# A change to a kernel

A Trainium2 kernel in raw Bass. Each change is traced through the code before it is run; then its result is given, and at the end why.

## The inputs

From the reference program:

~~~python
kernel_name = 'mk_flamingo_gated_d2_seqx_r2_b2eea4'
~~~

The reference program's inputs, by name, type and shape:

~~~text
x: float32 [16, 256, 512]
ctx_1024: float32 [16, 256, 512]
mask_Bx1xS2_fk0: float32 [16, 1, 256]
g_xattn: float32 [2]
g_ffn: float32 [2]
L0_xattn_Wq: float32 [512, 512]
L0_xattn_bq: float32 [512]
L0_xattn_Wk: float32 [512, 512]
L0_xattn_bk: float32 [512]
L0_xattn_Wv: float32 [512, 512]
L0_xattn_bv: float32 [512]
L0_xattn_Wo: float32 [512, 512]
L0_xattn_bo: float32 [512]
L0_ffn_controller: float32 [512, 16, 4]
L0_ffn_f1: float32 [512, 16, 4, 64]
L0_ffn_f2: float32 [16, 4, 64, 512]
L0_ffn_bias: float32 [16, 4, 64]
L1_ffn_ln_g: float32 [512]
L1_ffn_ln_b: float32 [512]
L1_ffn_w1: float32 [2048, 512]
L1_ffn_w2: float32 [512, 2048]
~~~

## The kernel

This version passes the check below. Parts that the changes do not touch are left out, as marked.

~~~python
from collections import defaultdict
from contextlib import ExitStack, contextmanager, nullcontext
import numpy as np
import concourse.bass as bass
from concourse import mybir
F32 = mybir.dt.float32
F32R = mybir.dt.float32r
BF16 = mybir.dt.bfloat16
I32 = mybir.dt.int32
ALU = mybir.AluOpType
ACT = mybir.ActivationFunctionType
AX = mybir.AxisListType
P = 128
B, S, D = 16, 256, 512
# ... lines 15 to 17 left out
TILES = B * NT
C = D // P
HC = P // DK
NE, ES, EF = 16, 4, 64
SL = NE * ES
GR = P // NE
# ... lines 24 to 26 left out
class Count:
    def __init__(self, eng, aside=None):
        self.eng, self.aside, self.n, self.marks, self.i, self.per = eng, aside, defaultdict(int), {}, None, {}
# ... lines 30 to 32 left out
    def next(self, sem, k=1):
        self.n[sem] += k
        return self.value(sem, self.n[sem])
# ... lines 36 to 47 left out
    def reuse(self, sem, depth=1, k=1):
        before = self.n[sem] - (depth - 1) * k
        self.n[sem] += k
        return self.value(sem, before) if before >= k else None
    def apart(self):
        self.eng.sem_inc(self.aside, 1)
    def loop(self, lo, hi, body):
        before = dict(self.n)
# ... lines 56 to 58 left out
        after = dict(self.n)
        self.per = {sem: v - before.get(sem, 0) for sem, v in after.items()}
        with self.eng.Fori(1, hi - lo) as i:
            self.i = i
            body(i + lo)
        for sem, per in self.per.items():
            assert self.n[sem] - after[sem] == per, "the peeled step and the loop's body differ"
            self.n[sem] += per * (hi - lo - 2)
        self.marks = {k: (sem, n + self.per.get(sem, 0) * (hi - lo - 2)) for k, (sem, n) in self.marks.items()}
        self.i, self.per = None, {}
@contextmanager
def semaphores(nc, prefix, names):
    sems = {n: nc.alloc_semaphore(prefix + n) for n in names}
    yield sems
# ... lines 73 to 78 stand in the diff
def radix_four():
    top, sign = 0x7F7FFFFF, 1 << 31
    rows = [[1 << 30, top, top, 0, sign | (top - 1)]]
    for r in range(1, ROUNDS):
        low = BITS - 1 - 2 * r
        rows.append([1 << low, 2 << low, 3 << low, 0, sign | ((2 << low) - 1)])
    return rows
def shape_constants():
    p = np.arange(P)
    g8 = np.arange(G)
    h16 = np.arange(H)
    f = np.float32
    tok = np.arange(NT)[None, :] * P + p[:, None]
    return {
        "c_ident": np.eye(P, dtype=f),
        "c_headmask": np.repeat((p[:, None] // DK == np.arange(HC)[None]).astype(f), G, axis=1),
        "c_gmask": np.where(STRIDE * g8[None, None, :] < tok[:, :, None], 0, NEG).astype(f).reshape(P, NT * G),
        "c_rowmask": (p[:, None] % STRIDE != 0).astype(f),
        "c_vmask": (np.arange(D)[None, :] // DK == p[:, None] // G).astype(f),
        "c_rmask": np.where((np.arange(S)[None, :] >= STRIDE * (p[:, None] % G)) | (np.arange(S)[None, :] % STRIDE == 0), 0, NEG).astype(f),
        "c_tie": np.tile(np.linspace(0.0, 1e-06, NE, dtype=f), (P, GR)),
# ... lines 100 to 105 stand in the diff
    xt = x.rearrange("b (t p) d -> b p t d", p=P)
    ct = ctx.rearrange("b (t p) d -> b p t d", p=P)
    with ExitStack() as es:
        sbt = lambda n, s, d=F32: es.enter_context(nc.sbuf_tensor("p1_" + n, s, d))
        W = {w: (sbt(f"W{w}h", [P, C, D], F32R), sbt(f"W{w}l", [P, C, D], F32R)) for w in "qkvo"}
        ident = sbt("ident", [P, P])
        identb = sbt("identb", [P, P], BF16)
        headmask = sbt("headmask", [P, HC, G])
        gmask = sbt("gmask", [P, NT, G])
# ... lines 115 to 124 left out
        half = lambda w, k: shared[w][:, k * NT * D:(k + 1) * NT * D].rearrange("p (t d) -> p t d", t=NT)
        stage = {w: shared[w][:, :].rearrange("p (c n) -> p c n", c=C) for w in "kvqo"}
        bo_s, gx_s = sbt("bo", [P, D]), sbt("gx", [P, 1])
        consts = [
# ... lines 129 to 145 left out
        qT, kT, prod = sbt("qT", [P, C, S]), sbt("kT", [P, C, S]), sbt("prod", [P, C, S])
# ... lines 147 to 172 left out
        ps = lambda n: es.enter_context(nc.psum_tensor("p1_" + n, [P, 512], F32))
# ... lines 174 to 183 left out
        block = es.enter_context(nc.Block())
        full = dict(F=True, M=True, T=True, L=True)
# ... lines 186 to 198 left out
        def _(sp):
# ... lines 200 to 202 left out
            def load(b, par):
                if (used := n.reuse(s["norm1"], 2, NT)) is not None:
                    sp.wait_ge(s["norm1"], used)
                    n.apart()
                if (used := n.reuse(s["xb_done"], 2)) is not None:
                    sp.wait_ge(s["xb_done"], used)
                    n.apart()
                sp.dma_start(xin[par][:, :, :], xt[b]).then_inc(s[f"x_in{par}"], 16)
                if (used := n.reuse(s["ctx_high"], 2, NT)) is not None:
                    sp.wait_ge(s["ctx_high"], used)
                    n.apart()
                sp.dma_start(cin[par][:, :, :], ct[b]).then_inc(s[f"c_in{par}"], 16)
# ... lines 215 to 220 left out
            def step(b, par, F, M, T, L):
# ... lines 222 to 246 left out
        def _(pe):
            n = Count(pe, s["aside_pe"])
            def turn(dst, src, idt=None):
                return pe.transpose(dst, src, (idt if idt is not None else ident)[0:src.shape[0], 0:src.shape[0]])
# ... lines 251 to 676 left out
def phase2a(nc, xparts, perm, gmask, f1, bias, f2, K, inter_d, w1, w2, asum):
    RING, WN = 4, 2
    WL = B // WN
    with ExitStack() as es:
        sbt = lambda n, s, d=F32: es.enter_context(nc.sbuf_tensor("p2_" + n, s, d))
# ... lines 682 to 688 left out
        ident = sbt("ident", [P, P])
        bias_r, biasT = sbt("bias_r", [SL // 2, P]), sbt("biasT", [P, SL // 2])
        wabs = [sbt(f"wabs{i}", [P, WN, D]) for i in range(2)]
        ps = lambda n: es.enter_context(nc.psum_tensor("p2_" + n, [P, 512], F32))
# ... lines 693 to 699 left out
        block = es.enter_context(nc.Block())
# ... lines 701 to 708 left out
        bank = lambda n, a: (pairs[(n - TAIL) % 4] if n >= TAIL else blay)[a]
# ... lines 710 to 749 left out
        def _(pool):
            for q in range(STEPS):
                sb, c = divmod(q, C)
                if q >= 2:
                    hidden_read(pool, q - 2)
                pool.dma_start(f1s[q % 2][:, :, :], f1v[c][:, sb * SB:(sb + 1) * SB, :]).then_inc(s[f"f1_in{q % 2}"], 16)
                for m in magnitudes_in(q + 1):
                    if m >= 2:
                        pool.wait_ge(s["abs_done"], WN * (m - 1))
                    pool.dma_start(wabs[m % 2][:, :, :], wv[m // WL][m % WL]).then_inc(s[f"abs_in{m % 2}"], 16)
# ... lines 760 to 920 left out
def phase2b3(nc, inter_d, perm, gmask, gf, x_mid, ctx, mask, gx, ln_g, ln_b, K, x3_d, hid, cand):
    XD, CD, AHEAD = 6, 5, 2
    with ExitStack() as es:
        sbt = lambda n, s, d=F32: es.enter_context(nc.sbuf_tensor("p3_" + n, s, d))
# ... lines 925 to 929 left out
        ident, identb = sbt("ident", [P, P]), sbt("identb", [P, P], BF16)
# ... lines 931 to 944 left out
        w1, w2, w5, w7 = [sbt(f"{n}", [P, NT]) for n in ("w1", "w2", "w5", "w7")]
        hh, ha = sbt("hh", [P, NT, D]), sbt("ha", [P, NT, D])
        ps = lambda n: es.enter_context(nc.psum_tensor("p3_" + n, [P, 512], F32))
        bo, bT, bO = [[ps(f"{n}{i}") for i in range(2)] for n in "sTO"]
        bS, bE = ps("S"), ps("E")
# ... lines 950 to 956 left out
        block = es.enter_context(nc.Block())
# ... lines 958 to 1302 left out
DF = 2048
FC = DF // P
IBITS = 17
WB = 4
TB = WB * P
NB = TILES // WB
OCT = 8
NC2 = NB * (TB // OCT) * 8
N1, N2 = B * S * D, B * S * DF
MAGIC = float(3 << 22)
QMAX, QMIN, QEPS = 127.0, -128.0, 1e-5
GELU_LOW = 0.1701
def quantile_ranks(n):
    at = np.float32(1.0 - 0.005) * np.float32(n - 1)
    low = float(np.floor(at))
    return int(n - low), int(n - np.ceil(at)), float(1 - (at - np.float32(low))), float(at - np.float32(low))
WQ = 4
WC = FC * D // WQ
GQ = WC // D
def ternary_turn(pe, bank, signs, halfid, g):
    for i in range(C):
        cols = slice((g * C + i) * P, (g * C + i + 1) * P)
        for k in range(2):
            mm = pe.matmul(bank[:, i * P:(i + 1) * P], signs[k][:, cols], halfid[:, :], start=(k == 0), stop=(k == 1))
    return mm
class Search:
    NAMES = "const_in asked told own aside flag_done".split()
    def __init__(self, nc, es, name, K, integers=False, sems=None, tot=None):
        sbt = lambda n, s, d=F32: es.enter_context(nc.sbuf_tensor(f"{name}_{n}", s, d))
        kind, self.nbits, self.join = (F32, IBITS, ALU.add) if integers else (I32, BITS, ALU.bitwise_or)
        self.cur, self.trial, self.keep = sbt("cur", [P, 1], kind), sbt("trial", [P, 1], kind), sbt("keep", [P, 1], I32)
        self.bits, self.K, self.table = sbt("bits", [P, self.nbits], kind), K, "c_ibits" if integers else "c_bits"
        self.cnt, self.least, self.least1 = sbt("cnt", [P, 1]), sbt("least", [P, 1]), sbt("least1", [1, 1])
        self.above, self.ones, self.ident = sbt("above", [P, 1]), sbt("ones", [P, P]), sbt("ident", [P, P])
        self.flag = sbt("flag", [P, 1], I32)
        self.tot = tot if tot is not None else es.enter_context(nc.psum_tensor(f"{name}_tot", [P, 512], F32))
# ... lines 1339 to 1341 left out
    def load(self, sp):
        sp.dma_start(self.bits[:, :], self.K[self.table]).then_inc(self.s["const_in"], 16)
        sp.dma_start(self.ident[:, :], self.K["c_ident"]).then_inc(self.s["const_in"], 16)
# ... lines 1345 to 1348 left out
        def step(i):
            extra(i)
            self.total(n, pe)
        n.loop(0, self.nbits, step)
    def find(self, dve, n, count, rank, unrolled=False):
        own = self.s["own"]
        dve.memset(self.cur[:, :], 0).then_inc(own, 1)
        dve.wait_ge(own, n.next(own))
        def step(i):
            dve.tensor_tensor(self.trial[:, :], self.cur[:, :], self.bits[:, bass.ds(i, 1)], self.join).then_inc(own, 1)
            dve.wait_ge(own, n.next(own))
            count(i, self.as_float(self.trial), ALU.is_ge)
            dve.wait_ge(self.s["told"], n.next(self.s["told"]))
            dve.tensor_scalar(self.keep[:, :], self.tot[:, 0:1], float(rank), None, ALU.is_ge).then_inc(own, 1)
            dve.wait_ge(own, n.next(own))
            n.apart()
            dve.copy_predicated(self.cur[:, :], self.keep[:, :], self.trial[:, :]).then_inc(own, 1)
            dve.wait_ge(own, n.next(own))
        if unrolled:
            for i in range(self.nbits):
                step(i)
        else:
            n.loop(0, self.nbits, step)
# ... lines 1372 to 1378 left out
        own = self.s["own"]
# ... lines 1380 to 1387 left out
        dve.tensor_reduce(self.least1[:, :], self.tot[0:1, 0:P], AX.X, ALU.min).then_inc(self.s["asked"], 1)
# ... lines 1389 to 1394 left out
        own = self.s["own"]
# ... lines 1396 to 1403 left out
def quantile1(nc, cand, hid, K, amax, w1, asum, w1T, gam, th, nth):
    rank, rank_above, low, high = quantile_ranks(N1)
    SIGN = {1 + i: i for i in range(2 * WQ)}
    TURN = {3 + 2 * k + i: (GQ * k + 2 * i, GQ * k + 2 * i + 1) for k in range(WQ) for i in range(2)}
    with ExitStack() as es:
        sw = es.enter_context(semaphores(nc, "qa_", [f"{q}_{n}" for q in ("q1", "q1s") for n in Search.NAMES] + """w_in quads_in trial_ready
            above_done act_counted counted4 told4 step4 consts halfid_done sums_full tsum_done gamma_done th_done signs_done turn_full turn_taken""".split()))
        fast, slow = Search(nc, es, "q1", K, sems=sw), Search(nc, es, "q1s", K, sems=sw)
        sbt = lambda n, s, d=F32: es.enter_context(nc.sbuf_tensor("q1_" + n, s, d))
        junk, junk2, junk_a, above = sbt("junk", [P, NC1]), sbt("junk2", [P, NC1]), sbt("junk_a", [P, NC1], BF16), sbt("over", [P, NC1])
        eighth, parts = sbt("eighth", [P, 1]), sbt("parts", [P, TILES // 2])
        quads, trial = sbt("quads", [P, ROUNDS * WAYS], I32), sbt("trial4", [P, WAYS], I32)
# ... lines 1416 to 1418 left out
        signs = [[sbt(f"signs{i}{k}", [P, WC], BF16) for k in range(2)] for i in range(2)]
        halfid = sbt("halfid", [P, P], BF16)
        ps = lambda n: es.enter_context(nc.psum_tensor("q1_" + n, [P, 512], F32))
        tot4, bsum, bturn = ps("tot4"), ps("sums"), [ps(f"turn{i}") for i in range(2)]
        block = es.enter_context(nc.Block())
        as_float = lambda a: a.bitcast(F32)
        @block.sync
        def _(sp):
            sp.dma_start(quads[:, :], K["c_quads"]).then_inc(sw["quads_in"], 16)
            fast.load(sp)
            sp.dma_start(W[:, :].rearrange("p (c k) -> p c k", c=FC), w1.rearrange("(c p) k -> p c k", p=P)).then_inc(sw["w_in"], 16)
            slow.load(sp)
        @block.scalar
        def _(act):
            def thresholds(w):
                act.activation(sink[:, :], bsum[:, w * B:(w + 1) * B], ACT.Copy, accum_out=tsum[:, w:w + 1]).then_inc(sw["tsum_done"], 1)
                act.wait_ge(sw["tsum_done"], w + 1)
                act.activation(gam[:, w:w + 1], tsum[:, w:w + 1], ACT.Identity, bias=eps[:, :], scale=1.0 / (DF * D)).then_inc(sw["gamma_done"], 1)
                act.wait_ge(sw["gamma_done"], w + 1)
                act.activation(th[:, w:w + 1], gam[:, w:w + 1], ACT.Copy, scale=0.5)
                act.activation(nth[:, w:w + 1], gam[:, w:w + 1], ACT.Copy, scale=-0.5).then_inc(sw["th_done"], 1)
            def sign(i):
                c, k = divmod(i, 2)
                if i == 0:
                    act.wait_ge(sw["w_in"], 16)
                    act.wait_ge(sw["th_done"], 2)
                if c >= 2 and k == 0:
                    act.wait_ge(sw["turn_full"], GQ * (c - 1))
                act.activation(signs[c % 2][k][:, :], W[:, c * WC:(c + 1) * WC], ACT.Sign, bias=(nth, th)[k][:, 0:1]).then_inc(sw["signs_done"], 1)
# ... lines 1448 to 1461 left out
        def _(pe):
# ... lines 1463 to 1491 left out
        def _(dve):
# ... lines 1493 to 1498 left out
            def count(i, trial, op):
                dve.tensor_scalar(junk[:, :], cand[:, :], trial, 0.0, op, ALU.add, accum_out=fast.cnt[:, :]).then_inc(fast.s["asked"], 1)
            def least_above(found):
                dve.tensor_scalar(junk[:, :], cand[:, :], found, 3e38, ALU.is_le, ALU.mult).then_inc(fast.s["own"], 1)
                dve.wait_ge(fast.s["own"], n.next(fast.s["own"]))
                dve.tensor_tensor(junk[:, :], junk[:, :], cand[:, :], ALU.max).then_inc(fast.s["own"], 1)
                dve.wait_ge(fast.s["own"], n.next(fast.s["own"]))
                dve.tensor_reduce(fast.least[:, :], junk[:, :], AX.X, ALU.min).then_inc(fast.s["asked"], 1)
# ... lines 1507 to 1509 left out
            for r in range(ROUNDS):
                dve.tensor_tensor(trial[:, :], fast.cur[:, :].broadcast_to([P, WAYS]), quads[:, r * WAYS:(r + 1) * WAYS], ALU.bitwise_or).then_inc(sw["trial_ready"], 1)
                dve.wait_ge(sw["trial_ready"], r + 1)
                for k, way in enumerate((0, 2)):
                    dve.tensor_scalar((junk, junk2)[k][:, :], cand[:, :], as_float(trial[:, way:way + 1]), 0.0, ALU.is_ge, ALU.add,
                                      accum_out=cnt4[:, way:way + 1]).then_inc(sw["counted4"], 1)
                if r == 0:
                    dve.wait_ge(fast.s["const_in"], n.next(fast.s["const_in"], 32))
                    dve.tensor_scalar(halfid[:, :], fast.ident[:, :], 0.5, None, ALU.mult).then_inc(sw["halfid_done"], 1)
                for g in TURN.get(r - 1, ()):
                    dve.wait_ge(sw["turn_full"], g + 1)
                    dve.tensor_scalar(w1T[:, :, g * P:(g + 1) * P], bturn[g % 2][:, :].rearrange("p (c k) -> p c k", c=C), MAGIC, MAGIC, ALU.add, ALU.subtract).then_inc(sw["turn_taken"], 1)
# ... lines 1522 to 1527 left out
            dve.tensor_reduce(eighth[:, :], cand[:, :].rearrange("p (k e) -> p k e", e=8)[:, :, 7], AX.X, ALU.max).then_inc(fast.s["own"], 1)
            dve.wait_ge(fast.s["own"], n.next(fast.s["own"]))
            dve.tensor_tensor(fast.cnt[:, :], eighth[:, :], fast.cur[:, :].bitcast(F32), ALU.is_ge).then_inc(fast.s["asked"], 1)
# ... lines 1531 to 1536 left out
            with dve.If(again > 0):
                m = Count(dve, slow.s["aside"])
                own = slow.s["own"]
                steps = TILES // 2
# ... lines 1541 to 1549 left out
                    dve.tensor_reduce(slow.cnt[:, :], parts[:, :], AX.X, ALU.add).then_inc(slow.s["asked"], 1)
                def least_of_all(found):
                    for k in range(steps):
                        magnitudes(k)
                        dve.tensor_scalar(junk2[:, :], junk[:, :], found, 3e38, ALU.is_le, ALU.mult).then_inc(own, 1)
                        dve.wait_ge(own, m.next(own))
                        dve.tensor_tensor(junk[:, :], junk[:, :], junk2[:, :], ALU.max).then_inc(own, 1)
                        dve.wait_ge(own, m.next(own))
                        dve.tensor_reduce(parts[:, k:k + 1], junk[:, :], AX.X, ALU.min).then_inc(own, 1)
                        dve.wait_ge(own, m.next(own))
                    dve.tensor_reduce(slow.least[:, :], parts[:, :], AX.X, ALU.min).then_inc(slow.s["asked"], 1)
                slow.find(dve, m, count_all, rank)
                slow.next_above(dve, m, count_all, least_of_all, rank_above)
                slow.finish(dve, m, amax, (low, high))
PAIR = 2 * P
HALF = FC // 2
NARROW = WB
NPAIR = TILES // 2
def z_product(pe, bank, w1T, qT, fc, first, tiles):
    for c in range(C):
        mm = pe.matmul(bank, w1T[:, c, fc * P:(fc + 1) * P], qT[:, bass.ds(first, tiles), c, :], start=(c == 0), stop=(c == C - 1))
    return mm
# ... lines 1572 to 1578 stand in the diff
    late = list(range(EARLY, NPAIR))
    after_gelu = {g: [late.pop(0) for _ in range(k)] for g, k in enumerate((2, 1, 1, 2, 1, 1, 2, 1))}
    assert not late
# ... lines 1582 to 1590 stand in the diff
        @block.sync
        def _(sp):
# ... lines 1593 to 1598 stand in the diff
                    turn(turns)
                    turns += 1
                j, t = divmod(n, WB)
                sp.wait_ge(s["gelu_done"], ready[n])
                sp.dma_start(g_d[:, j, t], Gs[j % R][:, t]).then_inc(s[f"spilled{j % R}"], 16)
            for i in range(R):
                sp.wait_ge(s[f"spilled{i}"], 16 * WB * len(range(i, NB, R)))
        @block.tensor
        def _(pe):
            for i, (n, tiles, f0, nf) in enumerate(groups):
                k = n // 2
                pe.wait_ge(s[f"turned{k % QB}"], 16 * (k // QB + 1))
# ... lines 1611 to 1621 stand in the diff
                    act.wait_ge(s[f"turned{k % QB}"], 16 * (k // QB))
                act.activation(q[k % QB][:, :, :], pair(k), ACT.Copy, bias=-MAGIC).then_inc(s["q_done"], 1)
            for k in range(EARLY):
                integers(k)
            act.wait_ge(s["scale_done"], 1)
            for i, (n, tiles, f0, nf) in enumerate(groups):
                j, t = divmod(n, WB)
                if j >= R:
                    if t == 0 and f0 == 0:
                        act.wait_ge(s[f"spilled{j % R}"], 16 * WB * (j // R))
                    act.wait_ge(s["max_done"], n - R * WB + tiles)
                elif j and t == 0 and f0 == 0:
                    act.wait_ge(s["q_done"], j * NPAIR // 2)
                act.wait_ge(s["z_full"], i + 1)
                if tiles == 1:
                    act.activation(Gs[j % R][:, t], bz[i % 2][:, :].rearrange("p (f n) -> p f n", f=nf), ACT.Gelu, scale=zs[:, 0:1]).then_inc(s["gelu_done"], 1)
                else:
                    act.activation(Gs[j % R][:, t:t + tiles, f0:f0 + nf, :], bz[i % 2][:, :].rearrange("p (f t n) -> p t f n", f=nf, t=tiles),
# ... lines 1640 to 1645 stand in the diff
            def own():
                dve.wait_ge(s["own"], n_.next(s["own"]))
            dve.reciprocal(full[:, :], amax[:, 0:1]).then_inc(s["own"], 1)
            own()
            dve.tensor_scalar(scale[:, :], full[:, :], QMAX, None, ALU.mult).then_inc(s["own"], 1)
            own()
            for k in range(NPAIR):
                dve.tensor_scalar(pair(k), pair(k), scale[:, :], MAGIC, ALU.mult, ALU.add).then_inc(s["rounded"], 1)
                dve.wait_ge(s["rounded"], k + 1)
                dve.tensor_scalar(pair(k), pair(k), MAGIC + QMAX, MAGIC + QMIN, ALU.min, ALU.max).then_inc(s["clipped"], 1)
                if k == 1:
# ... lines 1657 to 1662 stand in the diff
                for k in range(P // OCT):
# ... lines 1664 to 1757 stand in the diff
        self.zs, self.amax, self.gam, self.tg, self.g_d, self.x3_d, self.ov = zs, amax, gam, tg, g_d, x3_d, ov
        self.search = Search(nc, es, "q2s", K, sems=s, tot=bo)
        self.part = es.enter_context(nc.sbuf_tensor("q2s_part", [P, 1], F32))
        self.coef, self.scale = [es.enter_context(nc.sbuf_tensor("q2s_" + n, [P, 1], F32)) for n in ("coef", "scale")]
        self.g, self.mag, self.junk = rows[:, 0, :], rows[:, 1, :], rows[:, 2, :]
    def chunks_of(self, eng, i, body):
        with eng.Fori(0, NB) as j:
            with eng.Fori(0, FC) as fc:
                body(j, fc, i * (NB * FC) + j * FC + fc)
    def on_sync(self, sp):
# ... lines 1768 to 1770 left out
        for n in range(NB * WB):
            sp.dma_start(self.tile, self.g_d[:, n // WB, n % WB]).then_inc(s["r_in"], 16)
            sp.dma_start(self.y, self.x3_d[:, n, :]).then_inc(s["r_x"], 16)
# ... lines 1774 to 1797 left out
    def on_vector(self, dve):
        rank, _, low, high = quantile_ranks(N2)
        s, search, amax = self.s, self.search, self.amax
        dve.wait_ge(search.s["const_in"], 32)
        m = Count(dve, search.s["aside"])
        own = search.s["own"]
# ... lines 1804 to 1819 left out
            dve.tensor_copy(search.cnt[:, :], search.cnt[:, :]).then_inc(search.s["asked"], 1)
        search.find(dve, m, count_all, rank)
        search.finish(dve, m, amax, (low, high))
        def step(what):
            what.then_inc(own, 1)
            dve.wait_ge(own, m.next(own))
# ... lines 1826 to 1839 left out
class Sliced:
    def __init__(self, w1T, fc):
        self.w, self.first = w1T, fc * P
    def __getitem__(self, key):
        p, c, _ = key
        return self.w[p, c, bass.ds(self.first, P)]
def ffn(nc, Gs, spare, perm, g_d, w2T, gam, amax, gf, x3_d, out_d, cut, small, flag, rows, qT, w1T, zs, K):
    rank, prefix = quantile_ranks(N2)[0], "p8_"
    R, QR, LAG, YR, BEHIND = len(Gs), 4, 4, 8, 2
# ... lines 1849 to 1851 left out
    with ExitStack() as es:
        sbt = lambda n, s, d=F32: es.enter_context(nc.sbuf_tensor(prefix + n, s, d))
# ... lines 1854 to 1856 left out
        junk = spare[:, :].bitcast(BF16).rearrange("p (f n) -> p f n", f=FC)
        ones, cnt, total = sbt("ones", [P, P]), sbt("cnt", [P, NB * WB]), sbt("total", [P, 1])
        worse, below, magic = sbt("worse", [P, 1]), sbt("below", [P, 1]), sbt("magic", [P, 1])
        inv, s2 = sbt("inv", [P, 1]), sbt("s2", [P, 1])
# ... lines 1861 to 1868 left out
        block = es.enter_context(nc.Block())
# ... lines 1870 to 1883 left out
        def _(sp):
            sp.dma_start(gf_s[:, :], gf[1:2].rearrange("(a n) -> a n", a=1).broadcast_to([P, 1])).then_inc(s["gf_in"], 16)
            for n in range(RES, NB * WB):
                if n >= SLOTS:
                    sp.wait_ge(s["q_done"], n - SLOTS + 1)
                if n == RES:
                    sp.wait_ge(s["q_done"], 1)
                if n == SLOTS:
                    sp.wait_ge(s["counted"], 1)
                sp.dma_start(tile(n), g_d[:, order[n // WB], n % WB]).then_inc(s[f"g_in{n % SLOTS}"], 16)
            for n in range(NB * WB - WB, NB * WB):
                sp.wait_ge(s["y_done"], n + 1)
                sp.dma_start(ov[:, token_tile(n), :], y[n % YR][:, :]).then_inc(s["y_last"], 16)
            def stored():
                sp.wait_ge(s["y_last"], 16 * WB)
                for k in range(YR):
                    sp.wait_ge(s[f"y_out{k}"], 16 * len(range(k, NB * WB - WB, YR)))
            def after_stores(eng):
                stored()
                redo.on_sync(eng)
            again(sp, after_stores)
            stored()
        @block.gpsimd
        def _(pool):
            def load_x(n):
                pool.dma_start(y[n % YR][:, :], x3_d[:, token_tile(n), :]).then_inc(s[f"x_in{n % YR}"], 16)
            for n in range(YR):
                load_x(n)
            for n in range(NB * WB - WB):
                pool.wait_ge(s["y_done"], n + 1)
                pool.dma_start(ov[:, token_tile(n), :], y[n % YR][:, :]).then_inc(s[f"y_out{n % YR}"], 16)
                m = n - BEHIND
                if m >= 0 and m + YR < NB * WB:
                    pool.wait_ge(s[f"y_out{m % YR}"], 16 * (m // YR + 1))
                    load_x(m + YR)
            for k in range(YR):
                pool.wait_ge(s[f"y_out{k}"], 16 * len(range(k, NB * WB - WB, YR)))
        @block.tensor
        def _(pe):
            for n in range(NB * WB):
                pe.wait_ge(s["q_done"], n + 1)
                if n >= len(bo):
                    pe.wait_ge(s["y_done"], n - len(bo) + 1)
                for k in range(FC):
                    mm = pe.matmul(bo[n % len(bo)][:, :], Gq[n % QR][:, k, :], w2T[:, k, :], start=(k == 0), stop=(k == FC - 1))
                mm.then_inc(s["o_used"], 1)
            pe.wait_ge(s["asked"], 1)
            pe.wait_ge(s["y_done"], WB * NB)
            pe.matmul(bo[0][:, 0:1], ones[:, :], total[:, :], start=True, stop=True).then_inc(s["told"], 1)
            again(pe, redo.on_tensor)
        @block.scalar
        def _(act):
            act.wait_ge(s["scales"], 1)
            for n in range(NB * WB):
                arrived(act, n)
                if n:
                    act.wait_ge(s["counted"], n)
                act.activation(junk, tile(n), ACT.Sign, bias=below[:, :], accum_out=cnt[:, n:n + 1]).then_inc(s["counted"], 1)
                if by_act(n):
                    act.activation(tile(n), tile(n), ACT.Identity, bias=magic[:, :], scale=s2[:, :]).then_inc(s["rounded_act"], 1)
                if n == 1:
                    act.wait_ge(s["gf_in"], 16)
                    act.activation(tg[:, :], gf_s[:, :], ACT.Tanh).then_inc(s["tanh"], 1)
            again(act, redo.on_scalar)
        @block.vector
        def _(dve):
            n_ = Count(dve)
# ... lines 1951 to 1958 left out
            def integers(n):
# ... lines 1960 to 1971 left out
                clipped = dve.tensor_scalar(Gq[n % QR][:, :, :], whole, MAGIC + QMAX, MAGIC, ALU.min, ALU.subtract)
                clipped.then_inc(s["q_done"], 1)
            def combined():
                dve.tensor_scalar(coef[:, :], amax[:, 0:1], 1.0 / QMAX, gam[:, 1:2], ALU.mult, ALU.mult).then_inc(own, 1)
                dve.wait_ge(own, n_.next(own))
                dve.wait_ge(s["tanh"], 1)
                dve.tensor_tensor(coef[:, :], coef[:, :], tg[:, :], ALU.mult).then_inc(own, 1)
                dve.wait_ge(own, n_.next(own))
            def output(n):
# ... lines 1981 to 1983 left out
                dve.scalar_tensor_tensor(here, bo[n % len(bo)][:, :], coef[:, :], here, ALU.mult, ALU.add).then_inc(s["y_done"], 1)
            for n in range(NB * WB):
                integers(n)
                if n == LAG - 1:
                    combined()
                if n >= LAG:
                    output(n - LAG)
            for n in range(NB * WB - LAG, NB * WB):
                output(n)
            dve.tensor_reduce(total[:, :], cnt[:, :], AX.X, ALU.add).then_inc(s["asked"], 1)
            dve.wait_ge(s["told"], 1)
            dve.tensor_scalar(worse[:, :], bo[0][:, 0:1], float(2 * rank - N2), None, ALU.is_ge).then_inc(own, 1)
# ... lines 1996 to 2009 stand in the diff
    K = dict(zip(names, consts))
    dram = lambda n, s, d=F32: nc.dram_tensor(n, s, d).ap()
    x_one, x_three = dram("residual0", (B, P, NT, D)), dram("residual1", (P, TILES, D))
    xparts = dram("xparts", (B, P, C, NT, 3, P), BF16)
# ... lines 2014 to 2019 stand in the diff
        perm, gmask = sbt("perm", [P, TILES, SL], BF16), sbt("groupmask", [P, GR])
        phase1(nc, x, ctx, gx, Wq, bq, Wk, bk, Wv, bv, Wo, bo, ctrl, K, x_one, xparts, perm, gmask, vg_d)
        phase2a(nc, xparts, perm, gmask, f1, bias, f2, K, inter_d, w1, w2, asum)
        cand = sbt("cand1", [P, NC1])
        hid = sbt("hid", [P, TILES, D])
        phase2b3(nc, inter_d, perm, gmask, gf, x_one, ctx, mask, gx, ln_g, ln_b, K, x_three, hid, cand)
        gam, amax1 = sbt("gam", [P, 2]), sbt("amax1", [P, 1])
        th, nth = sbt("th", [P, 2]), sbt("nth", [P, 2])
# ... lines 2028 to 2034 stand in the diff
_OUTS = [((16, 256, 512), "float32")]
def kernel(**inputs):
    import numpy as _np
    import concourse.bacc as _bacc
    from concourse import mybir as _mybir
    from concourse.bass_utils import run_bass_kernel_spmd as _run
    nc = _bacc.Bacc("TRN2", target_bir_lowering=False, num_devices=1)
    arrays, args = {}, []
    for name in _INS:
        a = _np.ascontiguousarray(inputs[name])
        arrays[f"in_{name}_dram"] = a
        args.append(nc.dram_tensor(f"in_{name}_dram", a.shape, _mybir.dt.from_np(a.dtype), kind="ExternalInput").ap())
    names, consts = [], []
    for name, a in shape_constants().items():
        arrays[f"in_{name}_dram"] = a
        names.append(name)
        consts.append(nc.dram_tensor(f"in_{name}_dram", a.shape, _mybir.dt.from_np(a.dtype), kind="ExternalInput").ap())
# ... lines 2052 to 2056 left out
~~~

## The check

Each version is built for the chip and then run in the instruction-level simulator with its race detector on. The run must end, and the outputs must be finite and agree with the reference within bounds. A version can fail by a data race, a semaphore race, a deadlock, NaN or inf, wrong values, a read of memory that it has not written, or a refusal by the build. The simulator fills memory that was never written with NaN and refuses most reads of bytes that still belong to an earlier tile.

## Change 1, to the kernel above

~~~diff
--- before.py
+++ after.py
@@ -73,6 +73,7 @@
     nc.all_engine_barrier()
     nc.clear_and_free_semaphores(list(sems.values()))
     nc.all_engine_barrier()
+SPREAD = 256
 BITS = 31
 ROUNDS = (BITS + 1) // 2
 WAYS = 5
@@ -100,6 +101,7 @@
         "c_bits": np.tile((1 << np.arange(30, -1, -1)).astype(np.int32), (P, 1)),
         "c_quads": np.tile(np.array(radix_four(), dtype=np.int64).astype(np.uint32).view(np.int32).reshape(1, -1), (P, 1)),
         "c_ibits": np.tile((1 << np.arange(16, -1, -1)).astype(f), (P, 1)),
+        "c_grid": np.tile(np.arange(SPREAD).astype(f) - f(0.5), (P, 1)),
         "c_groupmask": (p[:, None] // NE == np.arange(GR)[None]).astype(f),
     }
 def phase1(nc, x, ctx, gx, Wq, bq, Wk, bk, Wv, bv, Wo, bo, ctrl, K, x_mid, xparts, perm, groupmask, vg_d):
@@ -1572,7 +1574,15 @@
 def product_groups():
     wide = [(n, 2, h * HALF, HALF) for n in range(0, NB * WB - NARROW, 2) for h in range(2)]
     return wide + [(n, 1, 0, FC) for n in range(NB * WB - NARROW, NB * WB)]
-def product_tops(nc, hid, qT, w1T, gam, amax, zs, Gs, g_d, cand):
+EST_TOP, EST_BITS = 15, 11
+NT2 = NC2 // NB
+EST_GROUPS = range(9, 9 + EST_BITS)
+MEAN_GROUP = EST_GROUPS[-1] + 2
+BASE_TILE = MEAN_GROUP + 3
+GRID_GROUP = BASE_TILE + 2
+HW = DF // 2
+def product_tops(nc, hid, qT, w1T, gam, amax, zs, Gs, g_d, cand, K, w2t_d, w2, th, nth, signs, room4, base, grid):
+    rank_here = quantile_ranks(N2)[0] / (NB * P)
     groups = product_groups()
     ready = [max(i for i, (first, tiles, *_) in enumerate(groups) if first <= n < first + tiles) + 1 for n in range(NB * WB)]
     QB, EARLY = 4, 5
@@ -1582,9 +1592,16 @@
     with ExitStack() as es:
         bz = [es.enter_context(nc.psum_tensor(f"p7_z{i}", [P, FC * P], F32)) for i in range(2)]
         q = [es.enter_context(nc.sbuf_tensor(f"p7_q{i}", [P, 2, D], BF16)) for i in range(QB)]
-        full, scale = [es.enter_context(nc.sbuf_tensor("p7_" + n, [P, 1], F32)) for n in ("full", "scale")]
+        sbt = lambda n, sh, d=F32: es.enter_context(nc.sbuf_tensor("p7_" + n, sh, d))
+        full, scale, inv = [sbt(n, [P, 1]) for n in ("full", "scale", "inv")]
+        bits, steps, ones = sbt("bits", [P, IBITS]), sbt("steps", [P, IBITS]), sbt("ones", [P, P])
+        minus_t, higher, above, level = [sbt(n, [P, 1]) for n in ("minus_t", "higher", "above", "level")]
+        mean, point, gelu_point, twice = [sbt(n, [P, 1]) for n in ("mean", "point", "gelu_point", "twice")]
+        compared, below = sbt("compared", [P, NT2], BF16), sbt("below", [P, HW], BF16)
+        wc = [room4[:, 0:HW], sbt("wc", [P, HW])[:, :]]
         s = es.enter_context(semaphores(nc, "p7_", ["own", "scale_done", "rounded", "clipped", "q_done", "z_full", "gelu_done", "max_done"]
-                                        + [f"turned{i}" for i in range(QB)] + [f"spilled{i}" for i in range(len(Gs))]))
+                                        + [f"turned{i}" for i in range(QB)] + [f"spilled{i}" for i in range(len(Gs))]
+                                        + "bits_in grid_in steps_done est_own est_done est_summed est_read mean_done base_own base_done grid_done w_minus w_signed w_in0 w_in1 w_out0 w_out1".split()))
         block = es.enter_context(nc.Block())
         R = len(Gs)
         pair = lambda k: hid[:, 2 * k:2 * k + 2, :]
@@ -1593,6 +1610,8 @@
             def turn(k):
                 sp.wait_ge(s["q_done"], k + 1)
                 sp.dma_start_transpose(qT[:, 2 * k:2 * k + 2, :, :].rearrange("p t c n -> p (t c) n"), q[k % QB][:, :, :].rearrange("p t d -> p (t d)")).then_inc(s[f"turned{k % QB}"], 16)
+            sp.dma_start(bits[:, :], K["c_ibits"]).then_inc(s["bits_in"], 16)
+            sp.dma_start(grid[:, :], K["c_grid"]).then_inc(s["grid_in"], 16)
             turns = 0
             for n in range(NB * WB):
                 while turns < min(NPAIR, 9 + 3 * (n // 2)):
@@ -1611,11 +1630,72 @@
                 if i >= 2:
                     pe.wait_ge(s["gelu_done"], i - 1)
                 bank = bz[i % 2][:, :].rearrange("p (f n) -> p f n", f=nf)
-                for f in range(nf):
+                if i == MEAN_GROUP:
+                    pe.wait_ge(s["est_done"], 1)
+                    pe.matmul(bz[i % 2][:, 0:1], ones[:, :], minus_t[:, :], start=True, stop=True).then_inc(s["est_summed"], 1)
+                for f in list(range(2, nf)) + [0, 1]:
+                    if i == MEAN_GROUP and f == 0:
+                        pe.wait_ge(s["est_read"], 1)
                     mm = z_product(pe, bank[:, f, :], w1T, qT, f0 + f, n, tiles)
                 mm.then_inc(s["z_full"], 1)
+        @block.gpsimd
+        def _(pool):
+            def load(i):
+                k, h = divmod(i, 2)
+                pool.dma_start(wc[i % 2], w2[k * P:(k + 1) * P, h * HW:(h + 1) * HW]).then_inc(s[f"w_in{i % 2}"], 16)
+            load(0)
+            load(1)
+            pool.wait_ge(s["clipped"], NPAIR)
+            for i in range(2 * C):
+                k, h = divmod(i, 2)
+                half = signs[:, h * HW:(h + 1) * HW]
+                pool.wait_ge(s[f"w_in{i % 2}"], 16 * (i // 2 + 1))
+                if i >= 2:
+                    pool.wait_ge(s[f"w_out{i % 2}"], 16 * (i // 2))
+                pool.tensor_scalar(half, wc[i % 2], th[:, 1:2], None, ALU.is_gt)
+                pool.tensor_scalar(below[:, :], wc[i % 2], nth[:, 1:2], None, ALU.is_lt).then_inc(s["w_minus"], 1)
+                pool.wait_ge(s["w_minus"], i + 1)
+                pool.tensor_tensor(half, half, below[:, :], ALU.subtract).then_inc(s["w_signed"], 1)
+                pool.wait_ge(s["w_signed"], i + 1)
+                pool.dma_start(w2t_d[k * P:(k + 1) * P, h * HW:(h + 1) * HW], half).then_inc(s[f"w_out{i % 2}"], 16)
+                if i + 2 < 2 * C:
+                    load(i + 2)
+            for k in range(2):
+                pool.wait_ge(s[f"w_out{k}"], 16 * C)
         @block.scalar
         def _(act):
+            n_ = Count(act)
+            def own():
+                act.wait_ge(s["est_own"], n_.next(s["est_own"]))
+            def estimate(r):
+                if r == 0:
+                    act.wait_ge(s["max_done"], WB)
+                    act.wait_ge(s["steps_done"], 1)
+                before = steps[:, IBITS - 1 - EST_TOP:IBITS - EST_TOP] if r == 0 else minus_t[:, :]
+                act.activation(compared[:, :], cand[:, 0:NT2], ACT.Sign, bias=before, accum_out=above[:, :]).then_inc(s["est_own"], 1)
+                own()
+                act.activation(higher[:, :], above[:, :], ACT.Sign, bias=level[:, :]).then_inc(s["est_own"], 1)
+                own()
+                k = IBITS - EST_TOP + r
+                step = act.activation(minus_t[:, :], higher[:, :], ACT.Identity, bias=before, scale=steps[:, k:k + 1])
+                if r < EST_BITS - 1:
+                    step.then_inc(s["est_own"], 1)
+                    own()
+                else:
+                    step.then_inc(s["est_done"], 1)
+            def average():
+                act.wait_ge(s["est_summed"], 1)
+                act.activation(mean[:, :], bz[MEAN_GROUP % 2][:, 0:1], ACT.Copy, scale=-1.0 / P).then_inc(s["est_read"], 1)
+                act.wait_ge(s["est_read"], 1)
+                for r, x in enumerate((mean, point)):
+                    act.activation(gelu_point[:, :], x[:, :], ACT.Gelu)
+                    act.activation(twice[:, :], x[:, :], ACT.Identity, bias=mean[:, :]).then_inc(s["est_own"], 1)
+                    own()
+                    act.activation(point[:, :], gelu_point[:, :], ACT.Identity, bias=twice[:, :], scale=-1.0).then_inc(s["mean_done"], 1)
+                    act.wait_ge(s["mean_done"], r + 1)
+            def thresholds():
+                act.wait_ge(s["base_done"], 1)
+                act.activation(grid[:, :], grid[:, :], ACT.Gelu, scale=zs[:, 0:1]).then_inc(s["grid_done"], 1)
             def integers(k):
                 act.wait_ge(s["clipped"], k + 1)
                 if k >= QB:
@@ -1640,6 +1720,13 @@
                                    ACT.Gelu, scale=zs[:, 0:1]).then_inc(s["gelu_done"], 1)
                 for k in after_gelu.get(i, ()):
                     integers(k)
+                if i in EST_GROUPS:
+                    estimate(i - EST_GROUPS[0])
+                if i == MEAN_GROUP - 1:
+                    average()
+                if i == GRID_GROUP:
+                    thresholds()
+            act.wait_ge(s["grid_done"], 1)
         @block.vector
         def _(dve):
             n_ = Count(dve)
@@ -1657,6 +1744,11 @@
                     dve.tensor_scalar(zs[:, 0:1], amax[:, 0:1], 1.0 / QMAX, None, ALU.mult).then_inc(s["own"], 1)
                     own()
                     dve.tensor_tensor(zs[:, 0:1], zs[:, 0:1], gam[:, 0:1], ALU.mult).then_inc(s["scale_done"], 1)
+            dve.memset(ones[:, :], 1.0)
+            dve.memset(level[:, :], float(NT2 - 2 * int(rank_here) + 1))
+            dve.reciprocal(inv[:, :], zs[:, :])
+            dve.wait_ge(s["bits_in"], 16)
+            dve.tensor_scalar(steps[:, :], bits[:, :], zs[:, :], -1.0, ALU.mult, ALU.mult).then_inc(s["steps_done"], 1)
             for n in range(NB * WB):
                 j, t = divmod(n, WB)
                 dve.wait_ge(s["gelu_done"], ready[n])
@@ -1664,94 +1756,74 @@
                     c = (n * (P // OCT) + k) * 8
                     a = dve.max(cand[:, c:c + 8], Gs[j % R][:, t, :, k * OCT:(k + 1) * OCT])
                 a.then_inc(s["max_done"], 1)
-def quantile2(nc, cand, K, zs, cut, small, amax, w2, w2T, th, nth, perm):
+                if n == BASE_TILE:
+                    dve.wait_ge(s["grid_in"], 16)
+                    dve.wait_ge(s["mean_done"], 2)
+                    dve.tensor_scalar(base[:, :], point[:, :], inv[:, :], MAGIC - SPREAD // 2, ALU.mult, ALU.add).then_inc(s["base_own"], 1)
+                    dve.wait_ge(s["base_own"], 1)
+                    dve.tensor_scalar(base[:, :], base[:, :], MAGIC, 0.0, ALU.subtract, ALU.max).then_inc(s["base_own"], 1)
+                    dve.wait_ge(s["base_own"], 2)
+                    dve.tensor_scalar(grid[:, :], grid[:, :], base[:, :], None, ALU.add).then_inc(s["base_done"], 1)
+def quantile2(nc, cand, K, zs, cut, small, amax, base, grid, w2t_d, w2T):
     rank, _, low, high = quantile_ranks(N2)
     assert high == 0
     NA = 9 * NC2 // 16
-    SIGN = {1 + 3 * c + k: (c, k) for c in range(WQ) for k in range(2)}
-    TURN = {2 + 3 * k + i: (GQ * k + 2 * i, GQ * k + 2 * i + 1) for k in range(WQ) for i in range(2)}
     with ExitStack() as es:
-        s = es.enter_context(semaphores(nc, "qb_", [f"q2_{n}" for n in Search.NAMES] + ["found", "gelu_done", "trial_ready", "at_done", "signed", "halfid_done", "w_in", "signs_done", "turn_full", "turn_taken"]))
-        fast = Search(nc, es, "q2", K, integers=True, sems=s)
-        junk = es.enter_context(nc.sbuf_tensor("q2_junk", [P, NC2 - NA], BF16))
-        junk_a = es.enter_context(nc.sbuf_tensor("q2_junk_a", [P, NA], BF16))
-        g, below, at, signs, half = [es.enter_context(nc.sbuf_tensor("q2_" + n, [P, k], F32)) for n, k in (("g", 1), ("below", 1), ("at", 1), ("signs", 1), ("half", P))]
-        wc = es.enter_context(nc.sbuf_tensor("q2_w", [P, WC], F32))
-        wsigns = [es.enter_context(nc.sbuf_tensor("q2_wsigns", [P, WC], BF16)), perm[:, :, :].rearrange("p t e -> p (t e)")]
-        halfid = es.enter_context(nc.sbuf_tensor("q2_halfid", [P, P], BF16))
-        bturn = [es.enter_context(nc.psum_tensor(f"q2_turn{i}", [P, 512], F32)) for i in range(2)]
+        sbt = lambda n, sh, d=F32: es.enter_context(nc.sbuf_tensor("q2_" + n, sh, d))
+        s = es.enter_context(semaphores(nc, "qb_", "consts at_ready signed counted told own found gelu_done w_turned".split()))
+        junk, junk_a = sbt("junk", [P, NC2 - NA], BF16), sbt("junk_a", [P, NA], BF16)
+        g, below, signs, cnt, keep, cur, lowest = [sbt(n, [P, 1]) for n in "g below signs cnt keep cur lowest".split()]
+        half, ones = sbt("half", [P, P]), sbt("ones", [P, P])
+        tot = es.enter_context(nc.psum_tensor("q2_tot", [P, 512], F32))
         block = es.enter_context(nc.Block())
+        widths = [SPREAD >> (i + 1) for i in range(SPREAD.bit_length() - 1)]
+        threshold = lambda i: grid[:, widths[i]:widths[i] + 1]
         @block.sync
         def _(sp):
-            fast.load(sp)
-            for k in range(WQ):
-                if k:
-                    sp.wait_ge(s["signs_done"], 2 * k)
-                sp.dma_start(wc[:, :], w2[k * P:(k + 1) * P, :]).then_inc(s["w_in"], 16)
+            sp.dma_start_transpose(w2T[:, :, :], w2t_d).then_inc(s["w_turned"], 16)
+            sp.wait_ge(s["w_turned"], 16)
         @block.tensor
         def _(pe):
-            n = Count(pe)
-            pe.wait_ge(fast.s["const_in"], n.next(fast.s["const_in"], 32))
-            def turn(g):
-                if g == 0:
-                    pe.wait_ge(s["halfid_done"], 1)
-                pe.wait_ge(s["signs_done"], 2 * (g // GQ + 1))
-                if g >= 2:
-                    pe.wait_ge(s["turn_taken"], g - 1)
-                ternary_turn(pe, bturn[g % 2], wsigns, halfid, g % GQ).then_inc(s["turn_full"], 1)
-            def step(i):
-                pe.wait_ge(s["signed"], n.next(s["signed"]))
-                pe.matmul(fast.tot[:, 0:1], half[:, :], signs[:, :], start=True, stop=False)
-                pe.wait_ge(fast.s["asked"], n.next(fast.s["asked"]))
-                pe.matmul(fast.tot[:, 0:1], fast.ones[:, :], fast.cnt[:, :], start=False, stop=True).then_inc(fast.s["told"], 1)
-                for g in TURN.get(i, ()):
-                    turn(g)
-            for i in range(IBITS):
-                step(i)
+            pe.wait_ge(s["consts"], 1)
+            for i in range(len(widths)):
+                pe.wait_ge(s["counted"], i + 1)
+                pe.matmul(tot[:, 0:1], ones[:, :], cnt[:, :], start=True, stop=False)
+                pe.wait_ge(s["signed"], i + 1)
+                pe.matmul(tot[:, 0:1], half[:, :], signs[:, :], start=False, stop=True).then_inc(s["told"], 1)
         @block.scalar
         def _(act):
-            n = Count(act)
-            def sign(c, k):
-                if k == 0:
-                    act.wait_ge(s["w_in"], 16 * (c + 1))
-                    if c:
-                        act.wait_ge(s["turn_full"], GQ * c)
-                act.activation(wsigns[k][:, :], wc[:, :], ACT.Sign, bias=(nth, th)[k][:, 1:2]).then_inc(s["signs_done"], 1)
-            def step(i):
-                act.wait_ge(s["trial_ready"], n.next(s["trial_ready"]))
-                act.activation(at[:, :], below[:, :], ACT.Gelu, scale=zs[:, 0:1]).then_inc(s["at_done"], 1)
-                act.wait_ge(s["at_done"], n.next(s["at_done"]))
-                act.activation(junk_a[:, :], cand[:, 0:NA], ACT.Sign, bias=at[:, :], scale=-1.0, accum_out=signs[:, :]).then_inc(s["signed"], 1)
-                if i in SIGN:
-                    sign(*SIGN[i])
-            for i in range(IBITS):
-                step(i)
+            for i in range(len(widths)):
+                act.wait_ge(s["at_ready"], i + 1)
+                act.activation(junk_a[:, :], cand[:, 0:NA], ACT.Sign, bias=threshold(i), scale=-1.0, accum_out=signs[:, :]).then_inc(s["signed"], 1)
             act.wait_ge(s["found"], 1)
             act.activation(cut[:, :], below[:, :], ACT.Gelu, scale=zs[:, 0:1])
-            act.activation(g[:, :], fast.cur[:, :], ACT.Gelu, scale=zs[:, 0:1]).then_inc(s["gelu_done"], 1)
+            act.activation(g[:, :], cur[:, :], ACT.Gelu, scale=zs[:, 0:1]).then_inc(s["gelu_done"], 1)
         @block.vector
         def _(dve):
-            n = Count(dve, fast.s["aside"])
             dve.memset(half[:, :], -0.5)
-            dve.memset(fast.ones[:, :], 1.0).then_inc(fast.s["own"], 1)
-            dve.wait_ge(fast.s["own"], n.next(fast.s["own"]))
-            dve.wait_ge(fast.s["const_in"], n.next(fast.s["const_in"], 32))
-            dve.tensor_scalar(halfid[:, :], fast.ident[:, :], 0.5, None, ALU.mult).then_inc(s["halfid_done"], 1)
-            def count(i, trial, op):
-                dve.tensor_scalar(below[:, :], trial, 0.5, None, ALU.subtract).then_inc(s["trial_ready"], 1)
-                dve.wait_ge(s["at_done"], n.next(s["at_done"]))
-                n.apart()
-                dve.tensor_scalar(junk[:, :], cand[:, NA:NC2], at[:, :], 0.0, op, ALU.add, accum_out=fast.cnt[:, :]).then_inc(fast.s["asked"], 1)
-                for t in TURN.get(i - 1, ()):
-                    dve.wait_ge(s["turn_full"], t + 1)
-                    k, f = divmod(t, GQ)
-                    dve.tensor_scalar(w2T[:, f * C:(f + 1) * C, k * P:(k + 1) * P], bturn[t % 2][:, :].rearrange("p (f k) -> p f k", f=C), MAGIC, MAGIC, ALU.add, ALU.subtract).then_inc(s["turn_taken"], 1)
-            fast.find(dve, n, count, rank - P * NA // 2, unrolled=True)
-            dve.tensor_scalar(below[:, :], fast.cur[:, :], 0.5, None, ALU.add).then_inc(s["found"], 1)
-            dve.wait_ge(s["gelu_done"], n.next(s["gelu_done"]))
-            dve.tensor_scalar(small[:, :], g[:, :], GELU_LOW, None, ALU.is_le)
-            dve.tensor_scalar(amax[:, :], g[:, :], QEPS, None, ALU.max).then_inc(s["found"], 1)
-            dve.wait_ge(s["found"], n.next(s["found"], 2))
+            dve.memset(ones[:, :], 1.0)
+            dve.tensor_copy(cur[:, :], base[:, :]).then_inc(s["consts"], 1)
+            dve.wait_ge(s["consts"], 1)
+            dve.sem_inc(s["at_ready"], 1)
+            for i, w in enumerate(widths):
+                dve.tensor_scalar(junk[:, :], cand[:, NA:NC2], threshold(i), 0.0, ALU.is_ge, ALU.add, accum_out=cnt[:, :]).then_inc(s["counted"], 1)
+                dve.wait_ge(s["told"], i + 1)
+                dve.tensor_scalar(keep[:, :], tot[:, 0:1], float(rank - P * NA // 2), None, ALU.is_ge).then_inc(s["own"], 1)
+                dve.wait_ge(s["own"], 2 * i + 1)
+                if w > 1:
+                    dve.scalar_tensor_tensor(grid[:, 0:w], grid[:, w:2 * w], keep[:, :], grid[:, 0:w], ALU.mult, ALU.max).then_inc(s["at_ready"], 1)
+                dve.scalar_tensor_tensor(cur[:, :], keep[:, :], float(w), cur[:, :], ALU.mult, ALU.add).then_inc(s["own"], 1)
+                dve.wait_ge(s["own"], 2 * i + 2)
+                if w > 1:
+                    dve.wait_ge(s["at_ready"], i + 2)
+            dve.tensor_scalar(below[:, :], cur[:, :], 0.5, None, ALU.add).then_inc(s["found"], 1)
+            dve.tensor_tensor(lowest[:, :], cur[:, :], base[:, :], ALU.is_le).then_inc(s["found"], 1)
+            dve.wait_ge(s["gelu_done"], 1)
+            dve.tensor_scalar(amax[:, :], g[:, :], QEPS, None, ALU.max)
+            dve.tensor_scalar(small[:, :], g[:, :], GELU_LOW, None, ALU.is_le).then_inc(s["found"], 1)
+            dve.wait_ge(s["found"], 3)
+            dve.tensor_tensor(small[:, :], small[:, :], lowest[:, :], ALU.max).then_inc(s["found"], 1)
+            dve.wait_ge(s["found"], 4)
 class Redo:
     def __init__(self, nc, es, s, rows, bz, tile, y, Gq, bo, qT, w1T, w2T, K, zs, amax, gam, tg, g_d, x3_d, ov):
         self.s, self.bz, self.tile, self.y, self.Gq, self.bo, self.qT, self.w1T, self.w2T = s, bz, tile, y, Gq, bo, qT, w1T, w2T
@@ -1996,14 +2068,16 @@
             dve.wait_ge(own, n_.next(own))
             dve.tensor_tensor(flag[:, :], worse[:, :], small[:, :], ALU.max).then_inc(s["flag_done"], 1)
             again(dve, redo.on_vector)
-def feed_forward(nc, es, room, spare, qT, w1T, w2T, gam, amax1, gf, K, x3_d, g_d, out_d, w2, th, nth, perm):
+def feed_forward(nc, es, room, spare, qT, w1T, w2T, gam, amax1, gf, K, x3_d, g_d, w2t_d, out_d, w2, th, nth, perm):
     sbt = lambda n, s, d=F32: es.enter_context(nc.sbuf_tensor(n, s, d))
     zs, amax2, cut, small, flag = sbt("zs", [P, 1]), sbt("amax2", [P, 1]), sbt("cut", [P, 1]), sbt("small", [P, 1]), sbt("flag", [P, 1], I32)
     Gs = [sbt("third", [P, WB, FC, P])] + [room[:, k * FC:(k + 1) * FC, :].rearrange("p (t a) (b n) -> p t (a b) n", t=WB, b=WB) for k in range(2)]
     with ExitStack() as e2:
         cand = e2.enter_context(nc.sbuf_tensor("cand2", [P, NC2], F32))
-        product_tops(nc, room, qT, w1T, gam, amax1, zs, Gs, g_d, cand)
-        quantile2(nc, cand, K, zs, cut, small, amax2, w2, w2T, th, nth, perm)
+        base, grid = [e2.enter_context(nc.sbuf_tensor(n, [P, k], F32)) for n, k in (("base", 1), ("grid", SPREAD))]
+        signs = perm[:, :, :].rearrange("p t e -> p (t e)")
+        product_tops(nc, room, qT, w1T, gam, amax1, zs, Gs, g_d, cand, K, w2t_d, w2, th, nth, signs, spare, base, grid)
+        quantile2(nc, cand, K, zs, cut, small, amax2, base, grid, w2t_d, w2T)
     ffn(nc, Gs, spare, perm, g_d, w2T, gam, amax2, gf, x3_d, out_d, cut, small, flag, room, qT, w1T, zs, K)
 def mk_flamingo_gated(nc, x, ctx, mask, gx, gf, Wq, bq, Wk, bk, Wv, bv, Wo, bo, ctrl, f1, f2, bias, ln_g, ln_b, w1, w2,
                       names, consts, out):
@@ -2014,6 +2088,7 @@
     vg_d = dram("global_values", (B, G, D))
     inter_d = dram("inter_d", (GB, SL, D))
     g_d = dram("activations", (P, NB, WB, FC, P))
+    w2t_d = dram("ternary2", (D, DF), BF16)
     with ExitStack() as es:
         sbt = lambda n, s, d=F32: es.enter_context(nc.sbuf_tensor(n, s, d))
         asum = [sbt(f"asum{k}", [P, B]) for k in range(2)]
@@ -2028,7 +2103,7 @@
         w1T, w2T = sbt("w1T", [P, C, DF], BF16), sbt("w2T", [P, FC, D], BF16)
         quantile1(nc, cand, hid, K, amax1, w1, asum, w1T, gam, th, nth)
         qT = sbt("qT", [P, TILES, C, P], BF16)
-        feed_forward(nc, es, hid, cand, qT, w1T, w2T, gam, amax1, gf, K, x_three, g_d, out, w2, th, nth, perm)
+        feed_forward(nc, es, hid, cand, qT, w1T, w2T, gam, amax1, gf, K, x_three, g_d, w2t_d, out, w2, th, nth, perm)
 _INS = ["x", "ctx_1024", "mask_Bx1xS2_fk0", "g_xattn", "g_ffn", "L0_xattn_Wq", "L0_xattn_bq", "L0_xattn_Wk", "L0_xattn_bk",
         "L0_xattn_Wv", "L0_xattn_bv", "L0_xattn_Wo", "L0_xattn_bo", "L0_ffn_controller", "L0_ffn_f1", "L0_ffn_f2", "L0_ffn_bias",
         "L1_ffn_ln_g", "L1_ffn_ln_b", "L1_ffn_w1", "L1_ffn_w2"]
~~~

### Trace

1. The diff, in order.
- Constants: `SPREAD = 256`, and input `c_grid` [P,256] holding j-0.5.
- Module constants: NT2, EST_GROUPS, MEAN_GROUP, BASE_TILE, GRID_GROUP, HW.
- `product_tops`: new SBUF tensors, 18 new semaphores, and two input DMAs on SP.
- PE: an extra matmul into `bz[i % 2][:, 0:1]`, and f order 2.. then 0, 1.
- A new Pool stream makes ternary w2 into `w2t_d`, using `perm` and `spare`.
- ACT: `estimate`, `average`, `thresholds`. DVE: `steps`, `inv`, `base`, `grid`.
- `quantile2`: 8 rounds over `grid` replace 17 rounds. PE turns are replaced by one DMA transpose into `w2T`.
- Callers: DRAM `w2t_d`, SBUF `base` and `grid`.

2. Numbers. NB*WB = 32 tiles, NC2 = 8*64*8 = 4096, NT2 = 512. Groups: 14 pairs times 2 = 28 wide, then 4 narrow. EST_GROUPS = 9..19, MEAN_GROUP = 21, BASE_TILE = 24, GRID_GROUP = 26. One tile writes 16*8 = 128 columns of `cand`, so `cand[:, 0:NT2]` is tiles 0..3, and `max_done` >= 4 covers it. Later DVE writes start at column 512, so they are disjoint from ACT's reads.

3. Can `estimate(0)` block? ACT is past group 9, so `gelu_done` = 10. Tiles 0..3 need 2, 2, 4, 4. `steps_done` needs `bits_in`, a DMA that SP issues before any wait. No cycle.

4. Estimate arithmetic. `steps[j]` = -2^(16-j)*zs. At r=0 `before` is column 1, -2^15*zs, and the step column is 2+r; the last, 12, is -16*zs. `above` = 2A-512, `level` = 512-80+1 = 433, and the sum 2(A-40)+1 is positive exactly when A >= 40. `higher` = +1 makes `minus_t` more negative, so the threshold rises. `est_own` gets 3 per round for r=0..9 (30), 2 at r=10 and 2 in `average`; each is followed by `own()`. The `minus_t` write at r=10 is followed through `est_done`.

5. Does DVE read `zs` in `reciprocal(inv, zs)` without a wait? The write carries `scale_done`, on which DVE does not wait. It happens at k == 1. After it come pairs k=2..15, each with `dve.wait_ge(s["rounded"], k + 1)` on a later DVE instruction. The Trainium skill states that VectorE's queue is strict FIFO, and a stale read was removed by a semaphore or one intervening op; here there are both. `inv` is read at tile 24 behind `mean_done` >= 2, which descends from `steps_done`, attached to an instruction after `reciprocal`. Closed. `ones` and `level` are covered by the same chain.

6. PE at i=21: it waits `gelu_done` >= 20, so group 19 has left `bz[1]`. It then waits `est_done`, which ACT produces after group 19. ACT after group 20 waits `est_summed`, which PE gives without needing anything of ACT beyond group 19. For pair k=10, turn(10) needs `q_done` 11, and all integers were finished by group 7. No cycle.

7. Is there a bank conflict when ACT reads `bz[1][:, 0:1]` while PE continues? nf = 8 and each f is 256 columns, so f=0 and 1 fill bank 0 (columns 0..511) and f=2..7 lie in banks 1..3. PE waits `est_read` before f == 0. The rule on bank times quadrant is met. In narrow groups f=2, 3 share a bank with 0, 1, but each product is a complete start..stop group; per the Trainium skill, the later `first_mm` clears bits and not data. Values survive.

8. `average`: mean = -sum/128 of `minus_t`, a Gelu value. Point = x + mean - Gelu(x), twice, inverts Gelu. `twice` carries `est_own`, and `gelu_point` precedes it in the FIFO. The second trip's overwrite follows `mean_done` >= 1. All operands are written first.

9. `base` at tile 24: `gelu_done` must be 26 and ACT reaches `thresholds` only after group 26 (27). ACT's group 26 itself needs `max_done` 26-12+2 = 16. No cycle. MAGIC-128 = 12582784 is exact in fp32, with spacing 1 in that binade, so the add rounds to an integer. `base_own` 1 and 2 are waited. `grid` = base + j - 0.5, then Gelu in place after `base_done`. `base` is uniform across partitions, because the ones matmul gives each row the same sum.

10. Pool. i=0..7, k=i//2, h=i%2. `perm` has 32*64 = 2048 bf16 columns, so halves of 1024 fit. `spare` viewed as bf16 must match a tile of 2048 elements, so it has 1024 fp32 columns, enough for `room4[:, 0:HW]`. `w_in` at i=6 waits 64 with four loads of that parity, one in flight at a time. `load(i + 2)` follows `w_signed` i+1, after both reads of `wc`. `half` is rewritten only after `w_out` 16*(i//2). Does the first `tensor_scalar` lack an increment? The skill says Pool's cores can run apart across instructions, but each core handles the same 16 partitions here and `below` follows in its queue, so `w_minus` covers `half`. The final waits are 16*4 = 64 on each. All operands are SBUF, legal for Pool. (w>th)-(w<nth) equals the former halved sum; a tie gives 0 in both.

11. `quantile2` handover. The block's end orders `w2t_d`, `grid`, `base`. The transpose reads [512, 2048] bf16 and fills [128, 16, 512]: element (p, f, d) is row d, column f*128+p, the same mapping as the old turn and as the existing qT call (1024 columns to 8 blocks of 128 rows). It is on SP, 2-byte, into SBUF, and the only transpose stream in the block. `w_turned` is waited.

12. Rounds. Widths are 128..1. i=0: ACT needs `at_ready` 1 from `sem_inc`, placed after `consts`. Both counters read grid[:,128]. PE waits `counted` 1, then `signed` 1, giving `told` 1. The count is A - 128*2304/2, matching `rank - P * NA // 2`. DVE: keep (own 1), grid 0:128 (at_ready 2), cur (own 2). i=3: w = 16, own 7 and 8, at_ready 5. i=7: w = 1, no grid write, own 15, 16. With keep 0, max(0, low) keeps positive entries; only index 0 can be negative and no threshold uses it. With keep 1, max picks the higher half. `cnt`, `signs` and `tot` are rewritten only after `told` and `own`.

13. The tail: `found` is 1 after `below`, 2 after `lowest`, 3 and 4 for `small`. ACT's wait at 1 needs only `below` and `cur`, both earlier on DVE. If the true quantile is under the window, `cur` stays at `base` and `lowest` sets `small`; if over it, ffn's `worse` test counts above `cut`. Either takes the redo, so a poor estimate does not become a wrong value.

14. product_tops: perm 4096, cand1 4096, hid 65536, w1T and w2T 32768, qT 32768, third 32768, cand2 16384, q 8192, grid 1024, wc 4096, below 2048, compared 1024, ones 512, steps and bits 136, in all 205448, plus some hundreds for small ones, against about 212,800. The old `quantile2` held 188416 of the same tensors plus 8192 junk, 8192 `q2_w`, 4096 signs and over 1.5 KiB more, about 210.8 thousand, and it fitted. PSUM: 8 banks in product_tops, one in quantile2.

15. Weighing. No fault was followed to an end. The riskiest access is the ACT read of `bz[1][:, 0:1]` in the middle of group 21, closed by the f order and `pe.wait_ge(s["est_read"], 1)`. What remains is the builder's view of the larger transpose and the redo path. The forecast is a pass.

Verdict before the run: it passes the check (chance of passing: 80 in 100).

### Result

The version passed the check. It also gave the right result on a Trainium2 chip.

## Why change 1 passed

A near version failed with a data race:

~~~text
PsumBankConflict: PSUM bank conflict (core 0): Activation READ(p7_z1) and the earlier PE WRITE(p7_z1) both use PSUM bank 4, partitions 0-31, and nothing orders them: the earlier instruction is PE instruction #6908 and engine Activation is only synchronized with PE instructions through #6904.
Prior Instruction I-12796 :  PE Matmult out=[dt.float32@p7_z1_set+256:[[2048, 128], [1, 256]]] in=[dt.bfloat16@qT_set+10624:[[16384, 128], [512, 2], [1, 128]], dt.bfloat16@w1T_set+7296:[[8192, 128], [1, 128]]] start_tensor_calc=False stop_tensor_calc=True tile_size=(128, 128) tile_position=(0, 0) 
[cut]
~~~

From that version to this one:

~~~diff
--- before.py
+++ after.py
@@ -1634,5 +1634,5 @@
                     pe.wait_ge(s["est_done"], 1)
                     pe.matmul(bz[i % 2][:, 0:1], ones[:, :], minus_t[:, :], start=True, stop=True).then_inc(s["est_summed"], 1)
-                for f in list(range(1, nf)) + [0]:
+                for f in list(range(2, nf)) + [0, 1]:
                     if i == MEAN_GROUP and f == 0:
                         pe.wait_ge(s["est_read"], 1)
~~~

The easiest place to break is group 21. PE puts the column sum in `bz[i % 2][:, 0:1]`, and ACT's `average()` reads it while PE goes on with the group.

There nf = 8 and each f covers 256 fp32 columns, so f = 0 and f = 1 fill the first 2 KiB bank of `p7_z1`, while f = 2..7 lie in the next three. `list(range(2, nf)) + [0, 1]` sends PE to those three banks first, and `pe.wait_ge(s["est_read"], 1)` before f = 0 holds back both f = 0 and f = 1 until ACT has read. The rule comes from the PSUM skill page and from the message: two engines must be ordered per bank and quadrant, not per address.

The near version used `range(1, nf)`, so f = 1 ran before the wait. Its message names the write at `p7_z1_set+256`. The operands decode to tile 20, c = 3 and fc = 9, which is f = 1 of group 21. ACT was synchronized through #6904, likely the summing matmul, and #6908 is the fourth matmul after it. The columns are disjoint from column 0, but the bank is the same.

The sum itself is ordered by `est_done`, `est_summed` and the earlier `gelu_done` wait of 20.

The trace in hindsight. The forecast was right. Step 7 decided it: it placed f = 0 and 1 in one bank, held behind `est_read`, and f = 2..7 in the other three; the near run reports the conflict that arises when f = 1 is not held. Step 1 is false in "18 new semaphores": the string adds 17 names. The other counts hold on recounting, among them `level` 433, 205448 bytes, `max_done` 16 and the `own` values 7, 8, 15 and 16. Step 10 sized `spare` from ffn's use of it, since the line defining NC1 is left out. The pass settles step 15's doubt that the build takes the larger transpose. It does not show that the redo path was taken on these inputs.

To carry over. When another engine reads a small result from a PSUM tensor while PE goes on writing that tensor, convert every reordered write to 2 KiB banks and check that all writes to the read bank and quadrant are ordered against the read, as here by `est_summed` before it and `est_read` after it, even at disjoint columns.
